# A change to a kernel

A Trainium2 kernel in raw Bass. Each change is traced through the code before it is run; then its result is given, and at the end why.

## The inputs

From the reference program:

~~~python
kernel_name = 'mk_gnn_resnorm_d2_gnn_r32_f093d8'
~~~

The reference program's inputs, by name, type and shape:

~~~text
x: float32 [50000, 128]
src: int32 [75000]
dst: int32 [75000]
L0_gnn_Wl0: float32 [128, 128]
L0_gnn_Wr0: float32 [128, 128]
L0_gnn_att0: float32 [128]
L0_gnn_b0: float32 [128]
L0_gnn_Wl1: float32 [128, 128]
L0_gnn_Wr1: float32 [128, 128]
L0_gnn_att1: float32 [128]
L0_gnn_b1: float32 [128]
L0_gnn_Wl2: float32 [128, 128]
L0_gnn_Wr2: float32 [128, 128]
L0_gnn_att2: float32 [128]
L0_gnn_b2: float32 [128]
L1_gnn_W1: float32 [128, 128]
L1_gnn_b1: float32 [128]
L1_gnn_WA: float32 [128, 128]
L1_gnn_WB: float32 [4, 128]
L1_gnn_W2: float32 [128, 256]
L1_gnn_b2: float32 [128]
~~~

## The kernel

This version passes the check below. Parts that the changes do not touch are left out, as marked.

~~~python
import concourse.bass as bass
from concourse import mybir
from contextlib import ExitStack
F32 = mybir.dt.float32
I32 = mybir.dt.int32
ALU = mybir.AluOpType
ACT = mybir.ActivationFunctionType
AX = mybir.AxisListType
P = 128
D = 128
N = 50000
E = 75000
MIX = 4
K = 8
COLS = -(-E // (P * 2 * K)) * 2 * K
CHUNKS = COLS // K
# ... lines 17 to 20 left out
NJ = N // P
KN = 3
NCHUNKS = NJ // KN
# ... lines 24 to 29 stand in the diff
    def __init__(self, eng, sem):
        self.eng, self.sem, self.n = eng, sem, 0
    def link(self, ins):
        self.n += 1
        ins.then_inc(self.sem, 1)
        self.eng.wait_ge(self.sem, self.n)
# ... lines 36 to 41 stand in the diff
        self.eng.sem_inc(self.sem, 1)
        self.eng.wait_ge(self.sem, self.n + 1)
        self.eng.sem_clear(self.sem)
        self.n = 0
def run_bodies(eng, count, body):
    body(0, first=True, last=False)
    with eng.Fori(1, count - 1, 1) as i:
        body(i, first=False, last=False)
    body(count - 1, first=False, last=True)
def build(nc, t, out):
    ctx = ExitStack()
    with ctx:
        def sb(name, shape, dt=F32):
            return ctx.enter_context(nc.sbuf_tensor(name, shape, dt))
        def sem(name):
# ... lines 57 to 63 stand in the diff
        ident = sb("ident", [P, P])
        ones = sb("ones", [P, P])
# ... lines 66 to 73 left out
        w2t = sb("w2t", [P, 2, D])
        b1_col = sb("b1_col", [P, 1])
# ... lines 76 to 81 stand in the diff
        mult = sb("mult", [P, COLS])
        head = sb("head", [P, COLS])
# ... lines 84 to 89 stand in the diff
        run_max = sb("run_max", [P, COLS + 1])
        run_sum = sb("run_sum", [P, COLS + 1])
        wide = sb("wide", [P, COLS])
        with ExitStack() as scope:
            edge_in = scope.enter_context(nc.sbuf_tensor("edge_in", [P, COLS + 2], I32))
            src_in = scope.enter_context(nc.sbuf_tensor("src_in", [P, COLS], I32))
            w_in = scope.enter_context(nc.sbuf_tensor("w_in", [P, 5 * D], F32))
# ... lines 97 to 103 stand in the diff
            padded = sem("padded")
            edges_in = sem("edges_in")
            weights_in = sem("weights_in")
            consts_made = sem("consts_made")
            weights_turned = sem("weights_turned")
            diag_made = sem("diag_made")
            nodes_spread = sem("nodes_spread")
            take_made = sem("take_made")
            take_turned = sem("take_turned")
            setup_chain = sem("setup_chain")
            with nc.Block() as block:
                @block.sync
                def _(sp):
                    sp.wait_ge(padded, 2)
                    dst, src = t["dst"], t["src"]
                    main = dst[0:FULL * COLS].rearrange("(p c) -> p c", c=COLS)
                    with nc.allow_non_contiguous_dma(reason="one word of each run"):
                        sp.dma_start(edge_in[0:FULL, 1:COLS + 1], main).then_inc(edges_in, 16)
                        sp.dma_start(edge_in[FULL:FULL + 1, 1:REST + 1],
                                     dst[FULL * COLS:E].rearrange("(p c) -> p c", p=1)).then_inc(edges_in, 16)
                        sp.dma_start(edge_in[1:FULL + 1, 0:1], main[:, COLS - 1:COLS]).then_inc(edges_in, 16)
                        sp.dma_start(edge_in[0:FULL - 1, COLS + 1:COLS + 2], main[1:FULL, 0:1]).then_inc(edges_in, 16)
                        sp.dma_start(edge_in[FULL - 1:FULL, COLS + 1:COLS + 2],
                                     dst[FULL * COLS:FULL * COLS + 1].rearrange("(p c) -> p c", p=1)).then_inc(edges_in, 16)
                        sp.dma_start(src_in[0:FULL, :],
                                     src[0:FULL * COLS].rearrange("(p c) -> p c", c=COLS)).then_inc(edges_in, 16)
                        sp.dma_start(src_in[FULL:FULL + 1, 0:REST],
                                     src[FULL * COLS:E].rearrange("(p c) -> p c", p=1)).then_inc(edges_in, 16)
                @block.scalar
                def _(act):
                    with nc.allow_non_contiguous_dma(reason="biases, a word for each partition"):
                        for l in range(3):
                            act.dma_start(wlr[:, l, 0:D], t[f"L0_gnn_Wl{l}"]).then_inc(weights_in, 16)
                            act.dma_start(wlr[:, l, D:2 * D], t[f"L0_gnn_Wr{l}"]).then_inc(weights_in, 16)
                            act.dma_start(att[:, l, :], t[f"L0_gnn_att{l}"].unsqueeze(0).broadcast_to([P, D])).then_inc(weights_in, 16)
                            act.dma_start(gat_bias[:, l:l + 1], t[f"L0_gnn_b{l}"].unsqueeze(1)).then_inc(weights_in, 16)
                        act.dma_start(b1_col[:, :], t["L1_gnn_b1"].unsqueeze(1)).then_inc(weights_in, 16)
                    act.dma_start(b2_rows[:, :], t["L0_gnn_b2"].unsqueeze(0).broadcast_to([P, D])).then_inc(weights_in, 16)
# ... lines 142 to 156 left out
                def _(pe):
# ... lines 158 to 161 left out
                    pe.transpose(ps_w2[:, 0:MIX], w_in[0:MIX, 4 * D:5 * D], ident[0:MIX, 0:MIX]).then_inc(weights_turned, 1)
                    pe.wait_ge(diag_made, 1)
                    pe.matmul(ps_g[:, 0:P], ones[:, :], diag[:, :], start=True, stop=True).then_inc(nodes_spread, 1)
                    pe.wait_ge(take_made, 1)
                    pe.transpose(ps_g[:, P:2 * P], take[:, :], ident[:, :]).then_inc(take_turned, 1)
                @block.vector
                def _(dve):
                    chain = Chain(dve, setup_chain)
                    dve.memset(edge_in[:, :], N).then_inc(padded, 1)
                    dve.memset(src_in[:, :], 0).then_inc(padded, 1)
                    dve.wait_ge(edges_in, 16 * 7)
                    chain.mark(dve.memset(gather_idx[:, COLS:COLS + 2 * K], 0))
                    chain.mark(dve.memset(count[:, 0:1], 0.0))
                    chain.mark(dve.tensor_copy(gather_idx[:, 0:COLS], src_in[:, ::-1]))
                    chain.link(dve.tensor_copy(edge_dst[:, :], edge_in[:, ::-1]))
                    here, before, after = edge_dst[:, 1:COLS + 1], edge_dst[:, 0:COLS], edge_dst[:, 2:COLS + 2]
# ... lines 178 to 185 left out
                    chain.link(dve.tensor_scalar(wide[:, :], wide[:, :], -1.0, 1.0, ALU.mult, ALU.add))
                    chain.link(dve.scalar_tensor_tensor(head[:, :], here, first_dst[:, 0:1], wide[:, :], ALU.is_equal, ALU.mult))
                    chain.link(dve.tensor_reduce(small[:, 0:1], head[:, :], AX.X, ALU.add))
# ... lines 189 to 194 stand in the diff
                    dve.wait_ge(consts_made, 4)
                    dve.tensor_scalar(diag[:, :], ident[:, :], first_dst[:, 0:1], None, ALU.mult).then_inc(diag_made, 1)
# ... lines 197 to 207 left out
        tables = [t["x"]] + gat_table
        signals = GatSignals(lambda name: sem(f"gat_{name}"))
        for l in range(3):
# ... lines 211 to 218 stand in the diff
                             dict(ident=ident, b2_rows=b2_rows, w1t=w1t, b1_col=b1_col))
        with ExitStack() as scope:
            mixing_pass(nc, scope, hidden, agg_table,
                        dict(ident=ident, gather_idx=gather_idx, scatter_idx=scatter_idx, cont=cont,
                             head=head, count=count, inv_count=inv_count,
                             fix_idx=fix_idx, take=take, wat=wat, wbt=wbt, wide=wide))
        with ExitStack() as scope:
            node_pass_out(nc, scope, agg_table, hidden, normed, out,
                          dict(ident=ident, ob_rows=ob_rows, w2t=w2t))
def gather(pool, dst, table, idx):
    return pool.indirect_dma_start(dst, None, table[:, :], bass.IndirectOffsetOnAxis(ap=idx, axis=0))
# ... lines 230 to 235 stand in the diff
        self.seed_turned = sem("seed_turned")
        self.seed_evacuated = sem("seed_evacuated")
        self.seed_projected = sem("seed_projected")
        self.idx_staged = sem("idx_staged")
        self.gathered = [sem(f"gathered{s}") for s in range(2)]
        self.turned = sem("turned")
        self.evacuated = sem("evacuated")
        self.projected = sem("projected")
        self.xlr_ready = sem("xlr_ready")
        self.summed = sem("summed")
        self.drop_ready = sem("drop_ready")
        self.grown_ready = sem("grown_ready")
# ... lines 248 to 254 stand in the diff
        self.fix_gathered = sem("fix_gathered")
        self.fix_scattered = sem("fix_scattered")
        self.fix_dve = sem("fix_dve")
        self.fix_pe = sem("fix_pe")
        self.fix_act = sem("fix_act")
def gat_layer(nc, scope, sg, l, table_in, table_out, w, att_rows, bias, c):
    def sb(name, shape, dt=F32):
        return scope.enter_context(nc.sbuf_tensor(f"g{l}_{name}", shape, dt))
    def ps(name):
        return scope.enter_context(nc.psum_tensor(f"g{l}_{name}", [P, 512], F32))
    rows = [sb(f"rows{s}", [P, K, D]) for s in range(2)]
    rows_t = [sb(f"rows_t{h}", [P, 4 * P]) for h in range(2)]
    xlr = [sb(f"xlr{s}", [P, K, 2 * D]) for s in range(2)]
    xr_kept = sb("xr_kept", [P, D])
    mixed = sb("mixed", [P, K, D])
    score = sb("score", [P, K])
# ... lines 271 to 283 stand in the diff
    ps_b = [ps(f"ps_b{j}") for j in range(2)]
    diag = sb("diag", [P, 2 * P])
    share = sb("share", [P, P + 1])
    share_t = sb("share_t", [P, P])
    fixed = sb("fixed", [P, D])
    st = sb("st", [P, 8])
    def activate(act, dst, src):
        if bias is None:
            return act.activation(dst, src, ACT.Copy)
        return act.activation(dst, src, ACT.Relu, bias=bias)
    BODIES = CHUNKS // 2
    DONE, TURNS = l * CHUNKS, l * BODIES
    with nc.Block() as block:
# ... lines 297 to 328 stand in the diff
            pe.transpose(ps_b[0][:, 0:P], rows[1][:, 0, :], c["ident"][:, :]).then_inc(sg.seed_turned, 1)
            pe.wait_ge(sg.seed_evacuated, l + 1)
            pe.matmul(ps_b[0][:, P:2 * P], rows_t[0][:, 0:P], w[:, D:2 * D], start=True, stop=True).then_inc(sg.seed_projected, 1)
            def body(i, first, last):
                for s in range(2):
                    n = i * 2 + s
                    at = n + DONE
                    pe.wait_ge(sg.gathered[s], (i + (TURNS + 1)) * (16 * K))
                    for h in range(2):
                        if not (first and s == 0):
                            pe.wait_ge(sg.evacuated, at * 2 - 1 + h)
                        for k in range(4):
                            ins = pe.transpose(ps_t[h][:, k * P:(k + 1) * P], rows[s][:, 4 * h + k, :], c["ident"][:, :])
                        ins.then_inc(sg.turned, 1)
                    for j in range(4):
# ... lines 344 to 347 left out
                        for k in range(2):
                            kk = (2 * j + k) % 4
                            ins = pe.matmul(ps_x[j][:, k * 2 * D:(k + 1) * 2 * D],
# ... lines 351 to 354 left out
        def _(act):
# ... lines 356 to 370 left out
            def body(i, first, last):
                for s in range(2):
                    n = i * 2 + s
                    at = n + DONE
# ... lines 375 to 381 left out
                    for k in range(K):
                        act.wait_ge(sg.share_ready, at + 1)
                        act.activation(part[:, k, :], xlr[s][:, k, 0:D], ACT.Copy,
                                       scale=new_share[:, k:k + 1]).then_inc(sg.part_ready, 1)
            run_bodies(act, BODIES, body)
        @block.vector
        def _(dve):
# ... lines 389 to 459 stand in the diff
            pool.wait_ge(sg.fix_scattered, 16 * (l + 1))
        @block.vector
        def _(dve):
            chain = Chain(dve, sg.chain)
            own_max, own_sum, top, own_share, total, inv = (st[:, j:j + 1] for j in range(6))
            last_max, last_sum = c["run_max"][:, COLS:COLS + 1], c["run_sum"][:, COLS:COLS + 1]
            chain.mark(dve.tensor_scalar(diag[:, 0:P], c["ident"][:, :], last_max, None, ALU.mult))
            chain.settle()
            dve.tensor_scalar(diag[:, P:2 * P], c["ident"][:, :], last_sum, None, ALU.mult).then_inc(sg.fix_dve, 1)
            chain.link(dve.tensor_tensor(c["wide"][:, :], c["run_max"][:, 1:COLS + 1], c["head"][:, :], ALU.mult))
            chain.link(dve.tensor_reduce(own_max, c["wide"][:, :], AX.X, ALU.add))
            chain.link(dve.tensor_tensor(c["wide"][:, :], c["run_sum"][:, 1:COLS + 1], c["head"][:, :], ALU.mult))
            chain.link(dve.tensor_reduce(own_sum, c["wide"][:, :], AX.X, ALU.add))
# ... lines 473 to 500 left out
        def _(pe):
            pe.wait_ge(sg.fix_dve, 5 * l + 1)
            pe.matmul(ps_b[1][:, 0:2 * P], c["ones"][:, :], diag[:, :], start=True, stop=True).then_inc(sg.fix_pe, 1)
# ... lines 504 to 510 stand in the diff
    def chunk(self, lag):
        return self.i * self.unroll + (self.u - lag)
    def slot(self, lag, ring):
        return (self.u - lag) % ring
    def turn(self, lag, ring):
        return self.i * (self.unroll // ring) + (self.u - lag) // ring
    def live(self, lag):
        n = self.chunk(lag)
        return not isinstance(n, int) or 0 <= n < self.total
# ... lines 520 to 538 stand in the diff
def is_tail(n):
    return isinstance(n, int) and n == NCHUNKS
def node_cols(n):
    return 1 if is_tail(n) else KN
def node_rows(table, n, store=False):
# ... lines 544 to 549 left out
class RowNorm:
    def __init__(self, sb, sem, rows, ring):
        self.rows, self.ring = rows, ring
# ... lines 553 to 568 left out
    def squares(self, act, v, lag=0):
# ... lines 570 to 572 left out
        for j in range(k):
            ins = act.activation(self.sq[:, r, j, :], self.rows[r][:, j, :], ACT.Square,
# ... lines 575 to 586 left out
    def normalise(self, dve, chain, v):
        n, r, k = v.chunk(2), v.slot(2, self.ring), node_cols(v.chunk(2))
        dve.wait_ge(self.rstd_ready, n + 1)
        for j in range(k):
            ins = dve.tensor_scalar(self.rows[r][:, j, :], self.rows[r][:, j, :], self.neg_mean[r][:, j:j + 1],
# ... lines 592 to 596 left out
def node_pass_hidden(nc, scope, x, gat_out, normed, hidden, c):
    def sb(name, shape, dt=F32):
        return scope.enter_context(nc.sbuf_tensor(f"nh_{name}", shape, dt))
    def ps(name):
        return scope.enter_context(nc.psum_tensor(f"nh_{name}", [P, 512], F32))
    def sem(name):
        return scope.enter_context(nc.semaphore(f"nh_{name}"))
    R = 8
    L = R
    total = NCHUNKS + 1
# ... lines 607 to 612 left out
    ps_y, ps_h, ps_b = ([ps(f"{name}{s}") for s in range(2)] for name in ("ps_y", "ps_h", "ps_b"))
# ... lines 614 to 617 left out
    turned = sem("turned")
# ... lines 619 to 625 left out
    chain_sem = sem("chain")
# ... lines 627 to 629 left out
            def step(v):
                if v.live(0):
                    n, r, k = v.chunk(0), v.slot(0, L), node_cols(v.chunk(0))
                    wait(sp, added, n - L + 1)
                    sp.dma_start(x_in[r][:, 0:k, :], node_rows(x, n)).then_inc(loaded[r], 16)
                    sp.dma_start(g_in[r][:, 0:k, :], node_rows(gat_out, n)).then_inc(loaded[r], 16)
                if v.live(8):
                    n, r, k = v.chunk(8), v.slot(8, R), node_cols(v.chunk(8))
                    sp.wait_ge(norm.y_ready, n + 1)
                    sp.dma_start(node_rows(normed, n, True), y[r][store_lo(n):P, 0:k, :]).then_inc(stored_y[r], 16)
                if v.live(9):
                    n, r, k = v.chunk(9), v.slot(9, R), node_cols(v.chunk(9))
                    sp.wait_ge(h_ready, n + 1)
                    sp.dma_start(node_rows(hidden, n, True), h[r][store_lo(n):P, 0:k, :]).then_inc(stored_h[r], 16)
# ... lines 644 to 652 left out
            def step(v):
                if v.live(0):
                    n, r, k = v.chunk(0), v.slot(0, L), node_cols(v.chunk(0))
                    pool.wait_ge(loaded[r], (v.turn(0, L) + 1) * 32)
                    pool.tensor_tensor(g_in[r][:, 0:k, :], g_in[r][:, 0:k, :],
                                       c["b2_rows"][:, :].unsqueeze(1).broadcast_to([P, k, D]),
                                       ALU.add).then_inc(biased, 1)
                if v.live(1):
                    norm.rstds(pool, v)
# ... lines 662 to 665 left out
            def step(v):
                if v.live(0):
                    n, r, q, k = v.chunk(0), v.slot(0, R), v.slot(0, L), node_cols(v.chunk(0))
                    dve.wait_ge(biased, n + 2)
                    wait(dve, stored_y[r], v.turn(0, R) * 16)
                    wait(dve, turned, n - R + 1)
                    dve.tensor_tensor(y[r][:, 0:k, :], x_in[q][:, 0:k, :], g_in[q][:, 0:k, :], ALU.add).then_inc(added, 1)
                    dve.wait_ge(added, n + 1)
                    norm.sums(dve, chain, v)
                if v.live(1):
                    norm.variances(dve, v)
                if v.live(2):
                    norm.normalise(dve, chain, v)
# ... lines 679 to 724 left out
def mixing_pass(nc, scope, hidden, agg_table, c):
    def sb(name, shape, dt=F32):
        return scope.enter_context(nc.sbuf_tensor(f"mx_{name}", shape, dt))
    def ps(name):
        return scope.enter_context(nc.psum_tensor(f"mx_{name}", [P, 512], F32))
    def sem(name):
        return scope.enter_context(nc.semaphore(f"mx_{name}"))
    R = 4
    K = KM
    MD = MIX * D
    LATE = 5
    rows = [sb(f"rows{r}", [P, K, D]) for r in range(R)]
    gidx = [sb(f"gidx{r}", [P, K], I32) for r in range(R)]
    sidx = [sb(f"sidx{r}", [P, K], I32) for r in range(R)]
# ... lines 739 to 747 left out
    outs = [sb(f"outs{r}", [P, K, D]) for r in range(R)]
    states = sb("states", [P, MIX + 1])
    own_small = sb("own_small", [P, MIX + 1])
    total = sb("total", [P, MD])
    fixed = sb("fixed", [P, D])
# ... lines 753 to 756 left out
    ps_b = ps("ps_b")
    idx_staged = sem("idx_staged")
    gathered = [sem(f"gathered{r}") for r in range(R)]
    turned = sem("turned")
# ... lines 761 to 770 left out
    mixed = sem("mixed")
    outs_ready = sem("outs_ready")
    scattered = [sem(f"scattered{r}") for r in range(R)]
    chain_sem = sem("chain")
    pool_passed = sem("pool_passed")
    fix_pe, fix_act, fix_dve, fix_scattered = sem("fix_pe"), sem("fix_act"), sem("fix_dve"), sem("fix_scattered")
# ... lines 777 to 872 left out
                dve.tensor_copy(gidx[n][:, :], c["gather_idx"][:, n * K:(n + 1) * K]).then_inc(idx_staged, 1)
# ... lines 874 to 880 left out
                dve.tensor_scalar(gidx[r][:, :], c["gather_idx"][:, bass.ds(c0 + R * K, K)], 0.0, None,
                                  ALU.add).then_inc(idx_staged, 1)
                wait(dve, own_added, n - 1)
                dve.tensor_tensor(head_diag[s][:, :, :], c["ident"][:, :].unsqueeze(1).broadcast_to([P, K, P]),
                                  c["head"][:, now].unsqueeze(2).broadcast_to([P, K, P]), ALU.mult).then_inc(diag_ready, 1)
# ... lines 886 to 910 left out
                    chain.mark(dve.tensor_scalar(sidx[r][:, :], c["scatter_idx"][:, bass.ds(n * K, K)], 0.0, None, ALU.add))
# ... lines 912 to 924 left out
            def step(v):
                if v.live(2):
                    prepare(v)
                for j in range(MIX):
                    if v.live(2):
                        accumulate(v, j)
                    if v.live(3):
                        contract(v, j)
# ... lines 933 to 957 left out
                chain.link(dve.tensor_tensor(c["wide"][:, :], series, c["head"][:, :], ALU.mult))
                chain.link(dve.tensor_reduce(own_small[:, m:m + 1], c["wide"][:, :], AX.X, ALU.add))
# ... lines 960 to 969 left out
def node_pass_out(nc, scope, agg_table, hidden, normed, out, c):
    def sb(name, shape, dt=F32):
        return scope.enter_context(nc.sbuf_tensor(f"no_{name}", shape, dt))
    def ps(name):
        return scope.enter_context(nc.psum_tensor(f"no_{name}", [P, 512], F32))
    def sem(name):
        return scope.enter_context(nc.semaphore(f"no_{name}"))
    R = 4
    L = 8
    total = NCHUNKS + 1
# ... lines 980 to 987 left out
    turned = sem("turned")
# ... lines 989 to 993 left out
    chain_sem = sem("chain")
# ... lines 995 to 997 left out
            def step(v):
                if v.live(0):
                    n, r, k = v.chunk(0), v.slot(0, L), node_cols(v.chunk(0))
                    wait(sp, added, n - L + 1)
                    for tile, table in ((parts[0][r], agg_table), (parts[1][r], hidden), (x_in[r], normed)):
                        sp.dma_start(tile[:, 0:k, :], node_rows(table, n)).then_inc(loaded[r], 16)
                if v.live(8):
                    n, r, k = v.chunk(8), v.slot(8, R), node_cols(v.chunk(8))
                    sp.wait_ge(norm.y_ready, n + 1)
                    sp.dma_start(node_rows(out, n, True), y[r][store_lo(n):P, 0:k, :]).then_inc(stored[r], 16)
# ... lines 1008 to 1014 left out
            def step(v):
                if v.live(0):
                    n, r, k = v.chunk(0), v.slot(0, L), node_cols(v.chunk(0))
                    pool.wait_ge(loaded[r], (v.turn(0, L) + 1) * 48)
                    pool.tensor_tensor(x_in[r][:, 0:k, :], x_in[r][:, 0:k, :],
                                       c["ob_rows"][:, :].unsqueeze(1).broadcast_to([P, k, D]),
                                       ALU.add).then_inc(biased, 1)
                if v.live(1):
                    norm.rstds(pool, v)
# ... lines 1024 to 1047 left out
            def step(v):
                if v.live(0):
                    n, s, k = v.chunk(0), v.slot(0, 2), node_cols(v.chunk(0))
                    for a in range(2):
                        act.wait_ge(turned, n * 2 + 1 + a)
                        wait(act, projected, n - 1)
                        act.activation(feat_t[a][s][:, 0:k * P], ps_f[a][s][:, 0:k * P], ACT.Gelu).then_inc(feat_ready, 1)
                if v.live(2):
                    norm.squares(act, v, 2)
# ... lines 1057 to 1092 left out
~~~

## The check

Each version is built for the chip and then run in the instruction-level simulator with its race detector on. The run must end, and the outputs must be finite and agree with the reference within bounds. A version can fail by a data race, a semaphore race, a deadlock, NaN or inf, wrong values, a read of memory that it has not written, or a refusal by the build. The simulator fills memory that was never written with NaN and refuses most reads of bytes that still belong to an earlier tile. The race detector takes semaphore waits and drains, with what follows from them, as order. Queue order serves between TensorE's matmuls and transposes, except in the row-tile case below; on another engine it does not order a compute instruction's write after an earlier compute instruction's read, whatever the distance. It also counts as data races, when nothing orders them, two engines on one PSUM bank and 32-partition quadrant, reads included; two matmuls from different row tiles of one tiling mode into one bank and quadrant; and two Pool instructions in which different Q7 cores both read or both write the same 16 partitions, the cores being counted from each operand's start partition. A wait on an engine's compute instruction covers its earlier compute instructions. Most reads of SBUF or PSUM bytes last written under another tensor's name are refused, padding included.

## Change 1, to the kernel above

~~~diff
--- before.py
+++ after.py
@@ -24,6 +24,11 @@
 TAIL = N - P * NJ
 BIG = 1.0e30
 SKIP = 65536.0
+PAIRS = COLS // 2
+KP = K // 2
+DUMP = N + 2
+ALONE = DUMP + 2 * P
+GAT_ROWS = ALONE + 2 * P
 EPS = 1e-05
 SLOPE = 0.2
 class Chain:
@@ -36,6 +41,10 @@
     def mark(self, ins):
         self.n += 1
         ins.then_inc(self.sem, 1)
+        return self.n
+    def after(self, n):
+        if n is not None:
+            self.eng.wait_ge(self.sem, n)
     def settle(self):
         self.eng.wait_ge(self.sem, self.n)
     def restart(self):
@@ -57,7 +66,7 @@
             return ctx.enter_context(nc.semaphore(name))
         def dram(name, shape):
             return nc.dram_tensor(name, shape, F32, kind="Internal").ap()
-        gat_table = [dram(f"gat_table{l}", (N, D)) for l in range(3)]
+        gat_table = [dram(f"gat_table{l}", (GAT_ROWS, D)) for l in range(3)]
         normed = dram("normed", (N, D))
         hidden = dram("hidden", (N, D))
         agg_table = dram("agg_table", (N, D))
@@ -76,6 +85,8 @@
         edge_dst = sb("edge_dst", [P, COLS + 2])
         gather_idx = sb("gather_idx", [P, COLS + 2 * K], I32)
         scatter_idx = sb("scatter_idx", [P, COLS], I32)
+        pair_idx = sb("pair_idx", [P, PAIRS], I32)
+        pick = sb("pick", [P, 3, PAIRS], I32)
         inherit = sb("inherit", [P, COLS], I32)
         cont = sb("cont", [P, COLS])
         pen = sb("pen", [P, COLS])
@@ -84,6 +95,7 @@
         count = sb("count", [P, COLS + 1])
         inv_count = sb("inv_count", [P, COLS])
         first_node = sb("first_node", [P, 1], I32)
+        own_row = sb("own_row", [P, 1], I32)
         fix_idx = sb("fix_idx", [P, 1], I32)
         take = sb("take", [P, P])
         take_pen = sb("take_pen", [P, P])
@@ -97,7 +109,9 @@
             first_dst = scope.enter_context(nc.sbuf_tensor("first_dst", [P, 1], F32))
             diag = scope.enter_context(nc.sbuf_tensor("diag", [P, P], F32))
             tri = scope.enter_context(nc.sbuf_tensor("tri", [P, P], F32))
-            small = scope.enter_context(nc.sbuf_tensor("small", [P, 4], F32))
+            small = scope.enter_context(nc.sbuf_tensor("small", [P, 8], F32))
+            both, only, dst_diff, pair_dst = (scope.enter_context(nc.sbuf_tensor(name, [P, PAIRS], F32))
+                                              for name in ("both", "only", "dst_diff", "pair_dst"))
             ps_w = scope.enter_context(nc.psum_tensor("ps_w", [P, 4 * D], F32))
             ps_w2 = scope.enter_context(nc.psum_tensor("ps_w2", [P, 4 * D], F32))
             ps_g = scope.enter_context(nc.psum_tensor("ps_g", [P, 4 * D], F32))
@@ -189,6 +203,38 @@
                     chain.link(dve.tensor_scalar(small[:, 1:2], small[:, 0:1], -SKIP, SKIP, ALU.mult, ALU.add))
                     chain.mark(dve.tensor_tensor(fix_idx[:, :], first_dst[:, :], small[:, 1:2], ALU.add))
                     chain.mark(dve.tensor_scalar(first_node[:, :], first_dst[:, :], float(N - 1), None, ALU.min))
+                    def pairs(ap):
+                        p2 = ap.rearrange("p (c t) -> p c t", t=2)
+                        return p2[:, :, 0], p2[:, :, 1]
+                    (end_a, end_b), (dst_a, dst_b), (head_a, head_b) = pairs(wide[:, :]), pairs(here), pairs(head[:, :])
+                    chain.mark(dve.tensor_copy(pick[:, 1, :], end_a))
+                    chain.mark(dve.tensor_copy(pick[:, 2, :], end_b))
+                    chain.link(dve.tensor_tensor(both[:, :], end_a, end_b, ALU.mult))
+                    chain.mark(dve.tensor_scalar(pick[:, 0, :], both[:, :], -1.0, 1.0, ALU.mult, ALU.add))
+                    chain.link(dve.tensor_tensor(only[:, :], end_a, both[:, :], ALU.subtract))
+                    chain.link(dve.tensor_tensor(dst_diff[:, :], dst_a, dst_b, ALU.subtract))
+                    chain.link(dve.tensor_tensor(dst_diff[:, :], dst_diff[:, :], only[:, :], ALU.mult))
+                    chain.link(dve.tensor_tensor(pair_dst[:, :], dst_b, dst_diff[:, :], ALU.add))
+                    dve.wait_ge(consts_made, 4)
+                    chain.link(dve.tensor_reduce(small[:, 2:3], tri[:, :], AX.X, ALU.add))
+                    chain.link(dve.tensor_scalar(small[:, 3:4], small[:, 2:3], 2.0, float(DUMP), ALU.mult, ALU.add))
+                    chain.link(dve.tensor_scalar(small[:, 4:5], small[:, 2:3], 2.0, float(ALONE), ALU.mult, ALU.add))
+                    chain.link(dve.tensor_tensor(only[:, :], only[:, :], end_b, ALU.add))
+                    chain.link(dve.tensor_scalar(only[:, :], only[:, :], -1.0, 1.0, ALU.mult, ALU.add))
+                    chain.link(dve.tensor_scalar(dst_diff[:, :], pair_dst[:, :], -1.0, small[:, 3:4], ALU.mult, ALU.add))
+                    chain.link(dve.tensor_tensor(dst_diff[:, :], dst_diff[:, :], only[:, :], ALU.mult))
+                    chain.link(dve.tensor_tensor(pair_dst[:, :], pair_dst[:, :], dst_diff[:, :], ALU.add))
+                    chain.link(dve.tensor_tensor(only[:, :], head_a, head_b, ALU.add))
+                    chain.link(dve.tensor_scalar(both[:, :], both[:, :], -1.0, 1.0, ALU.mult, ALU.add))
+                    chain.link(dve.tensor_tensor(only[:, :], only[:, :], both[:, :], ALU.mult))
+                    chain.link(dve.tensor_scalar(dst_diff[:, :], pair_dst[:, :], -1.0, small[:, 4:5], ALU.mult, ALU.add))
+                    chain.link(dve.tensor_tensor(dst_diff[:, :], dst_diff[:, :], only[:, :], ALU.mult))
+                    chain.mark(dve.tensor_tensor(pair_idx[:, :], pair_dst[:, :], dst_diff[:, :], ALU.add))
+                    chain.link(dve.tensor_reduce(small[:, 5:6], only[:, :], AX.X, ALU.add))
+                    chain.link(dve.tensor_tensor(small[:, 6:7], small[:, 4:5], first_dst[:, :], ALU.subtract))
+                    chain.link(dve.scalar_tensor_tensor(small[:, 6:7], small[:, 6:7], small[:, 5:6], first_dst[:, :], ALU.mult, ALU.add))
+                    chain.link(dve.tensor_tensor(small[:, 7:8], small[:, 6:7], small[:, 3:4], ALU.subtract))
+                    chain.mark(dve.scalar_tensor_tensor(own_row[:, :], small[:, 7:8], small[:, 0:1], small[:, 3:4], ALU.mult, ALU.add))
                     chain.link(dve.memset(wide[:, :], 1.0))
                     chain.link(dve.tensor_tensor_scan(count[:, 1:COLS + 1], cont[:, :], wide[:, :], 0.0, ALU.mult, ALU.add))
                     chain.mark(dve.reciprocal(inv_count[:, :], count[:, 1:COLS + 1]))
@@ -211,8 +257,8 @@
             with ExitStack() as scope:
                 gat_layer(nc, scope, signals, l, tables[l], tables[l + 1], wlr[:, l, :], att[:, l, :],
                           gat_bias[:, l - 1:l] if l else None,
-                          dict(ident=ident, ones=ones, gather_idx=gather_idx, scatter_idx=scatter_idx,
-                               inherit=inherit, pen=pen, mult=mult, head=head, first_node=first_node,
+                          dict(ident=ident, ones=ones, gather_idx=gather_idx, inherit=inherit, pen=pen, mult=mult, head=head, first_node=first_node,
+                               own_row=own_row, pair_idx=pair_idx, pick=pick,
                                fix_idx=fix_idx, take_pen=take_pen, run_max=run_max, run_sum=run_sum, wide=wide))
         with ExitStack() as scope:
             node_pass_hidden(nc, scope, t["x"], gat_table[2], normed, hidden,
@@ -230,6 +276,8 @@
 def scatter(pool, table, idx, rows):
     return pool.indirect_dma_start(table[:, :], bass.IndirectOffsetOnAxis(ap=idx, axis=0), rows, None,
                                    bounds_check=N - 1, oob_is_err=False)
+def scatter_block(pool, table, idx, rows):
+    return pool.indirect_dma_start(table[:, :], bass.IndirectOffsetOnAxis(ap=idx, axis=0), rows, None)
 class GatSignals:
     def __init__(self, sem):
         self.seed_gathered = sem("seed_gathered")
@@ -248,7 +296,7 @@
         self.share_ready = sem("share_ready")
         self.part_ready = sem("part_ready")
         self.outs_ready = sem("outs_ready")
-        self.scattered = [sem(f"scattered{s}") for s in range(2)]
+        self.scattered = sem("scattered")
         self.chain = sem("chain")
         self.pool_passed = sem("pool_passed")
         self.dve_passed = sem("dve_passed")
@@ -271,13 +319,15 @@
     drop = sb("drop", [P, 2 * K])
     grown = sb("grown", [P, 2 * K])
     inv_sum = sb("inv_sum", [P, K])
-    old_share = sb("old_share", [P, K])
+    old_share = [sb(f"old_share{s}", [P, K]) for s in range(2)]
     new_share = sb("new_share", [P, K])
     tmp = sb("tmp", [P, K])
     part = sb("part", [P, K, D])
-    outs = [sb(f"outs{s}", [P, K, D]) for s in range(2)]
-    gidx = [sb(f"gidx{s}", [P, K], I32) for s in range(2)]
-    sidx = [sb(f"sidx{s}", [P, K], I32) for s in range(2)]
+    second = sb("second", [P, KP, D])
+    blocks = [sb(f"blocks{s}", [P, KP, 2, D]) for s in range(2)]
+    gidx = [sb(f"gidx{r}", [P, K], I32) for r in range(4)]
+    sidx = [sb(f"sidx{s}", [P, KP], I32) for s in range(2)]
+    picked = sb("picked", [P, 3, KP], I32)
     mask = sb("mask", [P, K], I32)
     ps_t = [ps(f"ps_t{h}") for h in range(2)]
     ps_x = [ps(f"ps_x{j}") for j in range(4)]
@@ -297,32 +347,32 @@
         @block.gpsimd
         def _(pool):
             gather(pool, rows[1][:, 0, :], table_in, c["first_node"][:, 0:1]).then_inc(sg.seed_gathered, 16)
-            def gather_chunk(s):
-                for k in range(K):
-                    gather(pool, rows[s][:, k, :], table_in, gidx[s][:, k:k + 1]).then_inc(sg.gathered[s], 16)
-            def scatter_chunk(s):
-                for k in range(K):
-                    scatter(pool, table_out, sidx[s][:, k:k + 1], outs[s][:, k, :]).then_inc(sg.scattered[s], 16)
-            pool.wait_ge(sg.idx_staged, DONE + 1)
-            gather_chunk(0)
-            pool.wait_ge(sg.seed_turned, l + 1)
-            pool.wait_ge(sg.idx_staged, DONE + 2)
-            gather_chunk(1)
-            def body(i, first, last):
-                for s in range(2):
-                    n = i * 2 + s
-                    at = n + DONE
-                    if not last:
-                        pool.wait_ge(sg.turned, (at + 1) * 2)
-                        pool.wait_ge(sg.idx_staged, at + 3)
-                        pool.sem_inc(sg.pool_passed, 1)
-                        gather_chunk(s)
-                    pool.wait_ge(sg.outs_ready, at + 1)
+            def step(v):
+                if v.live(0):
+                    n, s, r = v.chunk(0), v.slot(0, 2), v.slot(0, 4)
+                    if not isinstance(n, int) or n >= 2:
+                        pool.wait_ge(sg.turned, (n + (DONE - 1)) * 2)
+                    elif n == 1:
+                        pool.wait_ge(sg.seed_turned, l + 1)
+                    pool.wait_ge(sg.idx_staged, n + (DONE + 1))
                     pool.sem_inc(sg.pool_passed, 1)
-                    scatter_chunk(s)
-            run_bodies(pool, BODIES, body)
-            for s in range(2):
-                pool.wait_ge(sg.scattered[s], 16 * K * (TURNS + BODIES))
+                if v.live(4):
+                    pool.wait_ge(sg.outs_ready, v.chunk(4) + (DONE + 1))
+                    pool.sem_inc(sg.pool_passed, 1)
+                for j in range(KP):
+                    if v.live(4):
+                        n, s = v.chunk(4), v.slot(4, 2)
+                        if not (isinstance(n, int) and n == 0 and j == 0):
+                            pool.wait_ge(sg.scattered, n * (16 * KP) + (DONE * KP + j) * 16)
+                            pool.sem_inc(sg.pool_passed, 1)
+                        scatter_block(pool, table_out, sidx[s][:, j:j + 1],
+                                      blocks[s][:, j, :, :].rearrange("p a d -> p (a d)")).then_inc(sg.scattered, 16)
+                    if v.live(0):
+                        s, r = v.slot(0, 2), v.slot(0, 4)
+                        for k in (2 * j, 2 * j + 1):
+                            gather(pool, rows[s][:, k, :], table_in, gidx[r][:, k:k + 1]).then_inc(sg.gathered[s], 16)
+            pipeline(pool, CHUNKS, 4, 4, 4, step)
+            pool.wait_ge(sg.scattered, 16 * KP * (DONE + CHUNKS))
         @block.tensor
         def _(pe):
             pe.wait_ge(sg.seed_gathered, 16 * (l + 1))
@@ -389,71 +439,161 @@
             chain = Chain(dve, sg.chain)
             chain.mark(dve.memset(c["run_max"][:, 0:1], -BIG))
             chain.mark(dve.memset(c["run_sum"][:, 0:1], 0.0))
-            chain.mark(dve.memset(outs[1][:, K - 1, :], 0.0))
-            dve.tensor_copy(gidx[0][:, :], c["gather_idx"][:, 0:K]).then_inc(sg.idx_staged, 1)
-            dve.tensor_copy(gidx[1][:, :], c["gather_idx"][:, K:2 * K]).then_inc(sg.idx_staged, 1)
+            chain.mark(dve.memset(second[:, KP - 1, :], 0.0))
+            chain.mark(dve.memset(blocks[1][:, KP - 1, 0, :], 0.0))
+            for r in range(4):
+                dve.tensor_copy(gidx[r][:, :], c["gather_idx"][:, r * K:(r + 1) * K]).then_inc(sg.idx_staged, 1)
             dve.wait_ge(sg.seed_projected, l + 1)
             chain.mark(dve.tensor_copy(xr_kept[:, :], ps_b[0][:, P:2 * P]))
             chain.settle()
             chain.restart()
-            def body(i, first, last):
-                for s in range(2):
-                    n = i * 2 + s
-                    at = n + DONE
-                    c0 = n * K
-                    now = bass.ds(c0, K)
-                    new = bass.ds(c0 + 1, K)
-                    run_max, run_sum = c["run_max"], c["run_sum"]
-                    if not last:
-                        dve.wait_ge(sg.gathered[s], (i + (TURNS + 1)) * (16 * K))
-                        dve.tensor_scalar(gidx[s][:, :], c["gather_idx"][:, bass.ds(c0 + 2 * K, K)], 0.0, None,
+            run_max, run_sum = c["run_max"], c["run_sum"]
+            done = {}
+            def inherit_xr(v, k):
+                s = v.slot(0, 2)
+                prev = xr_kept[:, :] if k == 0 else xlr[s][:, k - 1, D:2 * D]
+                chain.after(done.get("xr"))
+                done["xr"] = chain.mark(dve.copy_predicated(xlr[s][:, k, D:2 * D],
+                                                            mask[:, k:k + 1].broadcast_to([P, D]), prev))
+            def state(v, k):
+                n, s, j = v.chunk(1), v.slot(1, 2), k // 2
+                if k % 2 == 0:
+                    prev, to = second[:, (j - 1) % KP, :], blocks[s][:, j, 1, :]
+                else:
+                    prev, to = blocks[s][:, j, 1, :], second[:, j, :]
+                dve.wait_ge(sg.part_ready, n * K + (DONE * K + k + 1))
+                chain.after(done.get("state"))
+                done["state"] = chain.mark(dve.scalar_tensor_tensor(to, prev, old_share[s][:, k:k + 1], part[:, k, :],
+                                                                    ALU.mult, ALU.add))
+            def choose(v, j, part_of):
+                if not v.live(1):
+                    return
+                s = v.slot(1, 2)
+                low, high = blocks[s][:, j, 0, :], blocks[s][:, j, 1, :]
+                kept = blocks[1 - s][:, KP - 1, 0, :] if j == 0 else blocks[s][:, j - 1, 0, :]
+                def where(row):
+                    return picked[:, row, j:j + 1].broadcast_to([P, D])
+                if part_of == 0:
+                    chain.after(done.get("low"))
+                    done["copied"] = chain.mark(dve.tensor_copy(low, kept))
+                elif part_of == 1:
+                    chain.after(done["copied"])
+                    done["first"] = chain.mark(dve.copy_predicated(low, where(1), high))
+                elif part_of == 2:
+                    chain.after(done["first"])
+                    done["high"] = chain.mark(dve.copy_predicated(high, where(0), kept))
+                else:
+                    chain.after(done["first"])
+                    if j == KP - 1:
+                        chain.after(done["high"])
+                    ins = dve.copy_predicated(low, where(2), second[:, j, :])
+                    if j < KP - 1:
+                        done["low"] = chain.mark(ins)
+                    else:
+                        ins.then_inc(sg.outs_ready, 1)
+            def step(v):
+                new_chunk, old_chunk = v.live(0), v.live(1)
+                n, s = v.chunk(0), v.slot(0, 2)
+                at = n + DONE
+                now, new = bass.ds(n * K, K), bass.ds(n * K + 1, K)
+                if new_chunk:
+                    dve.wait_ge(sg.gathered[s], (v.turn(0, 2) + (TURNS + 1)) * (16 * K))
+                    if not isinstance(n, int) or n + 4 < CHUNKS:
+                        dve.tensor_scalar(gidx[v.slot(0, 4)][:, :], c["gather_idx"][:, bass.ds((n + 4) * K, K)], 0.0, None,
                                           ALU.add).then_inc(sg.idx_staged, 1)
-                    chain.link(dve.tensor_copy(mask[:, :], c["inherit"][:, now]))
-                    dve.wait_ge(sg.xlr_ready, (at + 1) * 4)
+                    chain.after(done.get("xr"))
+                    done["mask"] = chain.mark(dve.tensor_copy(mask[:, :], c["inherit"][:, now]))
+                if old_chunk:
+                    m, q = v.chunk(1), v.slot(1, 2)
+                    if not isinstance(m, int) or m >= 2:
+                        dve.wait_ge(sg.scattered, (m + (DONE - 1)) * (16 * KP))
+                    if not isinstance(m, int) or m >= 1:
+                        dve.wait_ge(sg.outs_ready, m + DONE)
+                    chain.mark(dve.tensor_scalar(sidx[q][:, :], c["pair_idx"][:, bass.ds(m * KP, KP)], 0.0, None, ALU.add))
+                    done["picked"] = chain.mark(dve.tensor_copy(picked[:, :, :], c["pick"][:, :, bass.ds(m * KP, KP)]))
+                if new_chunk:
+                    dve.wait_ge(sg.xlr_ready, at * 4 + 4)
+                    chain.after(done["mask"])
                     dve.sem_inc(sg.dve_passed, 1)
-                    for k in range(K):
-                        prev = xr_kept[:, :] if k == 0 else xlr[s][:, k - 1, D:2 * D]
-                        chain.link(dve.copy_predicated(xlr[s][:, k, D:2 * D],
-                                                       mask[:, k:k + 1].broadcast_to([P, D]), prev))
-                    chain.link(dve.tensor_copy(xr_kept[:, :], xlr[s][:, K - 1, D:2 * D]))
+                for k in range(K):
+                    if new_chunk:
+                        inherit_xr(v, k)
+                    if old_chunk:
+                        state(v, k)
+                if old_chunk:
+                    chain.after(done["state"])
+                if new_chunk:
+                    chain.after(done["xr"])
+                    done["kept"] = chain.mark(dve.tensor_copy(xr_kept[:, :], xlr[s][:, K - 1, D:2 * D]))
+                choose(v, 0, 0)
+                if new_chunk:
+                    chain.after(done["kept"])
                     dve.tensor_tensor(mixed[:, :, :], xlr[s][:, :, 0:D], xlr[s][:, :, D:2 * D], ALU.add).then_inc(sg.summed, 1)
+                choose(v, 0, 1)
+                if new_chunk:
                     dve.wait_ge(sg.summed, at + 1)
-                    chain.link(dve.scalar_tensor_tensor(mixed[:, :, :], mixed[:, :, :], SLOPE, mixed[:, :, :], ALU.mult, ALU.max))
-                    chain.link(dve.tensor_tensor(mixed[:, :, :], mixed[:, :, :],
-                                                 att_rows.unsqueeze(1).broadcast_to([P, K, D]), ALU.mult))
-                    chain.link(dve.tensor_reduce(score[:, :], mixed[:, :, :], AX.X, ALU.add))
-                    chain.link(dve.tensor_tensor_scan(run_max[:, new], c["pen"][:, now], score[:, :],
-                                                      run_max[:, bass.ds(c0, 1)], ALU.add, ALU.max))
+                    chain.mark(dve.scalar_tensor_tensor(mixed[:, :, :], mixed[:, :, :], SLOPE, mixed[:, :, :], ALU.mult, ALU.max))
+                    leaky = chain.n
+                choose(v, 0, 2)
+                if new_chunk:
+                    chain.after(leaky)
+                    weighted = chain.mark(dve.tensor_tensor(mixed[:, :, :], mixed[:, :, :],
+                                                            att_rows.unsqueeze(1).broadcast_to([P, K, D]), ALU.mult))
+                choose(v, 0, 3)
+                if new_chunk:
+                    chain.after(weighted)
+                    scored = chain.mark(dve.tensor_reduce(score[:, :], mixed[:, :, :], AX.X, ALU.add))
+                choose(v, 1, 0)
+                if new_chunk:
+                    if not isinstance(n, int) or n >= 1:
+                        dve.wait_ge(sg.share_ready, at)
+                    chain.after(scored)
+                    top = chain.mark(dve.tensor_tensor_scan(run_max[:, new], c["pen"][:, now], score[:, :],
+                                                            run_max[:, bass.ds(n * K, 1)], ALU.add, ALU.max))
+                choose(v, 1, 1)
+                if new_chunk:
+                    chain.after(top)
                     chain.mark(dve.tensor_tensor(drop[:, K:2 * K], score[:, :], run_max[:, new], ALU.subtract))
-                    chain.link(dve.tensor_tensor(tmp[:, :], run_max[:, now], c["pen"][:, now], ALU.add))
+                    sunk = chain.mark(dve.tensor_tensor(tmp[:, :], run_max[:, now], c["pen"][:, now], ALU.add))
+                choose(v, 1, 2)
+                if new_chunk:
+                    chain.after(sunk)
                     dve.tensor_tensor(drop[:, 0:K], tmp[:, :], run_max[:, new], ALU.subtract).then_inc(sg.drop_ready, 1)
+                choose(v, 1, 3)
+                for part_of in range(3):
+                    choose(v, 2, part_of)
+                if new_chunk:
                     dve.wait_ge(sg.grown_ready, at + 1)
-                    chain.link(dve.tensor_tensor(grown[:, K:2 * K], grown[:, K:2 * K], c["mult"][:, now], ALU.mult))
-                    chain.link(dve.tensor_tensor_scan(run_sum[:, new], grown[:, 0:K], grown[:, K:2 * K],
-                                                      run_sum[:, bass.ds(c0, 1)], ALU.mult, ALU.add))
-                    chain.mark(dve.reciprocal(inv_sum[:, :], run_sum[:, new]))
-                    chain.link(dve.tensor_tensor(tmp[:, :], grown[:, 0:K], run_sum[:, now], ALU.mult))
-                    chain.link(dve.tensor_tensor(old_share[:, :], tmp[:, :], inv_sum[:, :], ALU.mult))
+                    fresh = chain.mark(dve.tensor_tensor(grown[:, K:2 * K], grown[:, K:2 * K], c["mult"][:, now], ALU.mult))
+                choose(v, 2, 3)
+                if new_chunk:
+                    chain.after(fresh)
+                    total = chain.mark(dve.tensor_tensor_scan(run_sum[:, new], grown[:, 0:K], grown[:, K:2 * K],
+                                                              run_sum[:, bass.ds(n * K, 1)], ALU.mult, ALU.add))
+                choose(v, 3, 0)
+                if new_chunk:
+                    chain.after(total)
+                    inverse = chain.mark(dve.reciprocal(inv_sum[:, :], run_sum[:, new]))
+                    carried = chain.mark(dve.tensor_tensor(tmp[:, :], grown[:, 0:K], run_sum[:, now], ALU.mult))
+                choose(v, 3, 1)
+                if new_chunk:
+                    chain.after(carried)
+                    chain.mark(dve.tensor_tensor(old_share[s][:, :], tmp[:, :], inv_sum[:, :], ALU.mult))
+                choose(v, 3, 2)
+                if new_chunk:
+                    chain.settle()
                     dve.tensor_tensor(new_share[:, :], grown[:, K:2 * K], inv_sum[:, :], ALU.mult).then_inc(sg.share_ready, 1)
-                    if not first:
-                        dve.wait_ge(sg.scattered[s], (i + TURNS) * (16 * K))
-                    chain.link(dve.tensor_scalar(sidx[s][:, :], c["scatter_idx"][:, now], 0.0, None, ALU.add))
-                    for k in range(K):
-                        prev = outs[1 - s][:, K - 1, :] if k == 0 else outs[s][:, k - 1, :]
-                        dve.wait_ge(sg.part_ready, at * K + (k + 1))
-                        ins = dve.scalar_tensor_tensor(outs[s][:, k, :], prev, old_share[:, k:k + 1], part[:, k, :],
-                                                       ALU.mult, ALU.add)
-                        if k < K - 1:
-                            chain.link(ins)
-                        else:
-                            ins.then_inc(sg.outs_ready, 1)
-                    dve.wait_ge(sg.outs_ready, at + 1)
+                choose(v, 3, 3)
+            def settle():
+                chain.settle()
                 chain.restart()
-            run_bodies(dve, BODIES, body)
+                done.clear()
+            pipeline(dve, CHUNKS, 4, 1, 4, step, settle)
+            dve.wait_ge(sg.outs_ready, DONE + CHUNKS)
     with nc.Block() as block:
         @block.gpsimd
         def _(pool):
-            gather(pool, fixed[:, :], table_out, c["first_node"][:, 0:1]).then_inc(sg.fix_gathered, 16)
+            gather(pool, fixed[:, :], table_out, c["own_row"][:, 0:1]).then_inc(sg.fix_gathered, 16)
             pool.wait_ge(sg.fix_dve, 5 * l + 5)
             pool.wait_ge(sg.fix_gathered, 16 * (l + 1))
             scatter(pool, table_out, c["fix_idx"][:, 0:1], fixed[:, :]).then_inc(sg.fix_scattered, 16)
@@ -504,7 +644,7 @@
             pe.wait_ge(sg.fix_dve, 5 * l + 3)
             pe.transpose(ps_b[0][:, 0:P], share[:, 0:P], c["ident"][:, :]).then_inc(sg.fix_pe, 1)
             pe.wait_ge(sg.fix_dve, 5 * l + 4)
-            pe.matmul(ps_b[1][:, 2 * P:3 * P], share_t[:, :], outs[1][:, K - 1, :], start=True, stop=True).then_inc(sg.fix_pe, 1)
+            pe.matmul(ps_b[1][:, 2 * P:3 * P], share_t[:, :], second[:, KP - 1, :], start=True, stop=True).then_inc(sg.fix_pe, 1)
 class Step:
     def __init__(self, i, u, unroll, total):
         self.i, self.u, self.unroll, self.total = i, u, unroll, total
@@ -520,19 +660,17 @@
 def pipeline(eng, total, unroll, lags, ring, step, after=None):
     first = -(-(lags + ring) // unroll)
     last = total // unroll
-    for v in range(first * unroll):
-        step(Step(v // unroll, v % unroll, unroll, total))
-        if after:
-            after()
-    with eng.Fori(first, last, 1) as i:
-        for u in range(unroll):
+    def group(i, steps):
+        for u in range(steps):
             step(Step(i, u, unroll, total))
         if after:
             after()
-    for v in range(last * unroll, total + lags):
-        step(Step(v // unroll, v % unroll, unroll, total))
-        if after:
-            after()
+    for i in range(first):
+        group(i, unroll)
+    with eng.Fori(first, last, 1) as i:
+        group(i, unroll)
+    for v in range(last * unroll, total + lags, unroll):
+        group(v // unroll, min(unroll, total + lags - v))
 def wait(eng, sem, value):
     if not isinstance(value, int) or value > 0:
         eng.wait_ge(sem, value)
~~~

### Trace

1. The hunks, in order.
- Constants: PAIRS, KP=4, DUMP, ALONE, GAT_ROWS.
- `Chain.mark` returns a count, and `after` is added.
- `gat_table` grows to GAT_ROWS rows.
- New setup tensors: `pair_idx`, `pick`, `own_row`, `both`, `only`, `dst_diff`, `pair_dst`; `small` becomes [P, 8].
- Setup DVE code computes them.
- The layer's argument dict changes, and `scatter_block` is added.
- `scattered` becomes one semaphore.
- `outs` becomes `blocks` and `second`; `gidx` goes from 2 to 4 buffers; `sidx` has 4 columns; `old_share` is doubled; `picked` is new.
- The Pool and DVE bodies move from `run_bodies` to `pipeline`.
- The fix pass gathers by `own_row` and multiplies `second[:, KP - 1, :]`.
- `pipeline` runs `after` once per group of `unroll` steps.

2. Sizes. 75000/2048 rounds up to 37, so COLS=592, CHUNKS=74 and BODIES=37. PAIRS=296. DUMP=50002, ALONE=50258, GAT_ROWS=50514. No row written is above ALONE+2·127+1=50513, which is inside the table.

3. Does the pairing write correct rows? `end_a` and `end_b` come from `wide`, and columns run over descending destinations.
- Both end: low holds b's state at `dst_b` and high holds a's state. The pair fills two neighbouring rows if the destinations differ by one.
- One end: low is that state and high is `kept`, the previous finished state, rewritten at the row above with the same value.
- No end: the pair goes to DUMP+2p.
- A single-ended head has no `kept` of its own, and it goes to ALONE+2p. That keeps the zero in `kept` off another partition's row.

`own_row` selects the matching row: `small[:, 6:7]` if a head exists, otherwise the DUMP row, which is then written. The lines computing `first_dst` and `wide` are left out, so their exact meaning stays unproved, but nothing printed contradicts this reading.

4. Are the setup hazards closed? `pick[:, 0, :]` reads `both` under a mark, and the later rewrite of `both` follows several links, each waiting for a higher count. `wide` is overwritten by `chain.link(dve.memset(wide[:, :], 1.0))` after many links that followed the `pick` reads. `small[:, 2:3]` reads `tri` after `dve.wait_ge(consts_made, 4)`. These hold.

5. Are overlapping scatters ordered? Every block but the first waits `n * (16 * KP) + (DONE * KP + j) * 16`. For chunk 1, j=0 that is 64, exactly the four blocks of chunk 0. DVE reuses `blocks[q]` and `sidx[q]` after `(m + (DONE - 1)) * (16 * KP)`; m=2 gives 64 in layer 0, so chunk 0 has landed. The per-layer total is 74·64, which agrees with DONE·64 in the next layer.

6. Same-engine hazards on DVE. For m≥1, `dve.wait_ge(sg.outs_ready, m + DONE)` covers every earlier DVE instruction of the previous chunk, so `second`, `picked` and the `kept` row are safe. `state` waits for its predecessor, and `chain.after(done["state"])` precedes the choices. `high` is replaced only after `done["first"]`. `old_share[s]` is covered by `chain.settle()` before `new_share`. `new_share` and `part` are safe because `state` waits `part_ready` before the next `share_ready`. Closed.

7. Trip counts of `pipeline`. For DVE, `pipeline(dve, CHUNKS, 4, 1, 4, step, settle)` gives first=ceil(5/4)=2 and last=18. Static v=0..7 come first, then Fori i=2..17 (chunks 8..71), then a tail group of three steps, v=72..74. For Pool, first=2, the loop is the same, and the tail is v=72..77. Every chunk is gathered once and scattered once.

8. Does `idx_staged` agree with DONE? Pool waits `pool.wait_ge(sg.idx_staged, n + (DONE + 1))` with `DONE = l * CHUNKS`, so each layer must add exactly 74.
- The prologue adds 4, from `for r in range(4)`.
- The step adds 1 if `not isinstance(n, int) or n + 4 < CHUNKS`.
- Static chunks 0..7 all satisfy it: 8.
- Loop chunks 8..71 have a non-integer n, so all stage: 64. Chunk 71 reads columns 600..607, which is inside `gather_idx`'s 608 columns.
- Chunks 72 and 73 fail the test: 0.

The sum is 4+8+64=76. The old code added 2+36·2=74.

9. Consequence in layer 1. `signals` is made once before the loop over l, no printed line clears `idx_staged`, and its waits use a running DONE. Layer 1 therefore starts with the semaphore at 76. Chunk 0 waits for 75 and chunk 1 for 76, so both waits are already met.

Chunk 0's Pool step has no other wait: the `turned` and `seed_turned` branches are for n≥2 and n==1. Pool then issues `gather(pool, rows[s][:, k, :], table_in, gidx[r][:, k:k + 1])` from the new `g1_gidx0`. DVE first runs four memsets and only then `dve.tensor_copy(gidx[r][:, :], ...)`. Could the seed gather order them? It is issued by Pool and depends on nothing from DVE in this block. For chunk 1, `seed_turned` comes from PE after that same seed gather, again without DVE's copy. Nothing orders the write of `gidx[0]` before its read.

10. Which symptom? The wait is met by increments already complete, so the semaphore itself is not contested. The Trainium skill puts the SWDGE first byte near 1 µs, and the seed gather occupies Pool first, so DVE's short memsets and copy may well land in time. The values could then be right, and an unordered read against a write is what remains. If Pool is quicker, the read meets bytes of layer 0's tensors. Layer 2 starts four increments ahead, which is worse.

11. Remaining places. `gathered[s]` adds 128 per turn, 37 turns per slot, agreeing with TURNS. `outs_ready` and `share_ready` add 74 each. The `gidx[r]` overwrite in chunk n follows the wait on `gathered[s]` for that chunk, so the old indices have been consumed.

12. Weighing. Layer 0 traces clean. At the start of layer 1 the two surplus `idx_staged` increments release Pool's first gathers before DVE's index copies, on every schedule. The forecast is a data race on `g1_gidx0`; a read of unwritten or stale bytes is the second possibility, if Pool wins in time.

Verdict before the run: it fails with a data race (chance of passing: 5 in 100).

### Result

The version failed with a data race.

~~~text
RaceCondition: Single-core race (core 0)
WRITE(g1_gidx0) without proper synchronization with prior op READ(g1_gidx0) that updates gat_gathered0 to 4752, but this WRITE only waited on gat_gathered0 >= 4736.
Prior Instruction I-3405 :  PL DMACopy out=[dt.float32@g1_rows0_set:[[1024, 128], [1, 128]]] in=[dt.float32@gat_table0_set:[[128, 50514], [1, 128]], dt.int32@g1_gidx0_set:[[8, 128], [1, 1]], R[Pool_last_index_3403]] queue=qPoolDynamic mode=Copy oob_is_err=True cce_op=AluOpType.bypass single_packet=False ant_dge_precooked=False  update:S[gat_gathered0]+=16
Current Instruction I-4629 : DVE TensorCopy out=[dt.int32@g1_gidx0_set:[[8, 128], [1, 8]]] in=[dt.int32@gather_idx_set:[[608, 128], [1, 8]]]  update:S[gat_idx_staged]++1
~~~

## Trying a fix

Steps 8 and 9 found this. DVE's write I-4629 of g1_gidx0 waited only for gat_gathered0 >= 4736, layer 0's total of 37·128. Pool's read I-3405, which raises it to 4752, needed DVE's copy. The wait's base must grow by 76 for each layer.

~~~diff
--- before.py
+++ after.py
@@ -355,5 +355,5 @@
                     elif n == 1:
                         pool.wait_ge(sg.seed_turned, l + 1)
-                    pool.wait_ge(sg.idx_staged, n + (DONE + 1))
+                    pool.wait_ge(sg.idx_staged, n + (l * (CHUNKS + 2) + 1))
                     pool.sem_inc(sg.pool_passed, 1)
                 if v.live(4):
~~~

Layer 1 starts at 76 and chunk 0 now waits for 77, the first new index copy; layer 2 waits for 153. Chunks 70 and 71 still stage unused indices, inside the 608 columns and after their own gathers. Layer 0's waits are unchanged, and no other printed wait uses idx_staged. The remaining risk is a fault in the fix pass or in the later passes whose pipeline grouping changed, hidden until now. Chance of passing: 84 in 100.

The patched version passed the check.

The pass confirms that a base of 76 per layer makes each layer's waits count its own index copies, though the patched version was not run on a chip. It cures the fault, adds no order beyond that, and keeps the four `gidx` buffers. With the present unroll and loop bounds, `CHUNKS + 2` fits only a chunk count that leaves 2 when divided by 4, as 74 does. The guard `n + 4 < CHUNKS` still lets chunks 70 and 71 stage unused columns.

## Why change 1 failed

The deciding rule comes from the code: on a semaphore that runs on across layers, a wait meant for one of this layer's increments must also count those that earlier layers made. Before the change, `if not last` kept the increments per layer equal to `CHUNKS`, so `DONE` was the right base. The Trainium skill says that engines synchronise only through semaphores, so a chip could gather with stale indices too.

The trace in hindsight. The forecast was right. Steps 8 and 9 decided it, and the run of the patched version bears them out.

Step 10 left open which access comes first. The message lists the gather's READ as prior and the DVE WRITE as current, and it reports a race rather than an unwritten read. Whether the gathered values were wrong is not shown.

The second possibility in step 12, stale bytes in `g1_gidx0`, has the same cause, and the patched version removes it through `n + (l * (CHUNKS + 2) + 1)`.

Step 3 rested on the left-out `first_dst` and `wide` lines. The failing run did not settle its row arithmetic; the patched version's outputs agree with the reference, which supports it.

To carry over. When a staging loop moves to a pipeline whose guard is always true for a symbolic chunk number, recount the increments per layer, prologue, static steps, loop and tail, against the per-layer offset in the waits of the other engine. Here the surplus increments come after the last ones that the layer's own waits need, so they show only from the next layer's first waits on. The surplus grows with each layer: the waits come early by all the surplus of the layers before.
